# Rework of the kernel's tail: the last table's sum copies, transposes and the exactness count of the final two tiles

A Trainium2 kernel in raw Bass, reviewed for correctness before it was run.

## The reference

~~~python
import numpy as np
import jax
import jax.numpy as jnp
def _softmax(x, axis=-1):
    return jax.nn.softmax(x, axis=axis)
def _gelu(x):
    return jax.nn.gelu(x, approximate=True)
def _silu(x):
    return jax.nn.silu(x)
def _sigmoid(x):
    return jax.nn.sigmoid(x)
def _layernorm(x, axis=-1, eps=1e-05):
    m = jnp.mean(x, axis=axis, keepdims=True)
    v = jnp.var(x, axis=axis, keepdims=True)
    return (x - m) / jnp.sqrt(v + eps)
def _scatter_add(tgt, idx, src, axis=0):
    return tgt.at[idx].add(src)
def _segment_sum(src, seg, n):
    return jax.ops.segment_sum(src, seg, n)
kernel_name = 'mk_rec_standalone_d1_rec_r8_ec5f32'
def setup_inputs(seed: int=0):
    np.random.seed(seed)
    _w = jnp.asarray
    def _rec_inputs():
        import jax
        import jax.numpy as jnp
        _rk = jax.random.key(seed)
        r_x0 = jax.random.bernoulli(jax.random.fold_in(_rk, 1), 1e-05, (1024, 12500)).astype(jnp.float32)
        r_x1 = jax.random.bernoulli(jax.random.fold_in(_rk, 2), 2e-05, (1024, 6250)).astype(jnp.float32)
        r_x2 = jax.random.bernoulli(jax.random.fold_in(_rk, 3), 5e-05, (1024, 2500)).astype(jnp.float32)
        r_x3 = jax.random.bernoulli(jax.random.fold_in(_rk, 4), 0.0001, (1024, 1250)).astype(jnp.float32)
        r_x4 = jax.random.bernoulli(jax.random.fold_in(_rk, 5), 0.0002, (1024, 625)).astype(jnp.float32)
        r_x5 = jax.random.bernoulli(jax.random.fold_in(_rk, 6), 0.0005, (1024, 250)).astype(jnp.float32)
        r_x6 = jax.random.bernoulli(jax.random.fold_in(_rk, 7), 0.001, (1024, 1000)).astype(jnp.float32)
        r_x7 = jax.random.bernoulli(jax.random.fold_in(_rk, 8), 0.002, (1024, 500)).astype(jnp.float32)
        r_x8 = jax.random.bernoulli(jax.random.fold_in(_rk, 9), 0.005, (1024, 200)).astype(jnp.float32)
        r_x9 = jax.random.bernoulli(jax.random.fold_in(_rk, 10), 0.01, (1024, 100)).astype(jnp.float32)
        return (r_x0, r_x1, r_x2, r_x3, r_x4, r_x5, r_x6, r_x7, r_x8, r_x9)
    r_x0, r_x1, r_x2, r_x3, r_x4, r_x5, r_x6, r_x7, r_x8, r_x9 = _rec_inputs()
    def _L0_rec_setup():
        import jax, jax.numpy as jnp
        import numpy as np
        VOCABS = [12500, 6250, 2500, 1250, 625, 250, 1000, 500, 200, 100]
        BATCH = 1024
        EMB_DIM = 64
        key = jax.random.key(seed)
        inp = {}
        for i, v in enumerate(VOCABS):
            key, k_idx, k_w = jax.random.split(key, 3)
            idx = jax.random.randint(k_idx, (BATCH,), 0, v)
            inp[f'x{i}'] = jax.nn.one_hot(idx, v, dtype=jnp.float32)
            inp[f'w{i}'] = jax.random.normal(k_w, (v, EMB_DIM), dtype=jnp.float32) * 0.05
        return inp
    _L0_rec_all = _L0_rec_setup()
    _L0_rec_in = {k: v for k, v in _L0_rec_all.items() if k in ('w0', 'w1', 'w2', 'w3', 'w4', 'w5', 'w6', 'w7', 'w8', 'w9')}
    del _L0_rec_all
    return {'r_x0': r_x0, 'r_x1': r_x1, 'r_x2': r_x2, 'r_x3': r_x3, 'r_x4': r_x4, 'r_x5': r_x5, 'r_x6': r_x6, 'r_x7': r_x7, 'r_x8': r_x8, 'r_x9': r_x9, 'L0_rec_w0': _L0_rec_in['w0'], 'L0_rec_w1': _L0_rec_in['w1'], 'L0_rec_w2': _L0_rec_in['w2'], 'L0_rec_w3': _L0_rec_in['w3'], 'L0_rec_w4': _L0_rec_in['w4'], 'L0_rec_w5': _L0_rec_in['w5'], 'L0_rec_w6': _L0_rec_in['w6'], 'L0_rec_w7': _L0_rec_in['w7'], 'L0_rec_w8': _L0_rec_in['w8'], 'L0_rec_w9': _L0_rec_in['w9']}
def reference(r_x0, r_x1, r_x2, r_x3, r_x4, r_x5, r_x6, r_x7, r_x8, r_x9, L0_rec_w0, L0_rec_w1, L0_rec_w2, L0_rec_w3, L0_rec_w4, L0_rec_w5, L0_rec_w6, L0_rec_w7, L0_rec_w8, L0_rec_w9):
    import jax
    import jax.numpy as jnp
    def _L0_rec_ref(x0, x1, x2, x3, x4, x5, x6, x7, x8, x9, w0, w1, w2, w3, w4, w5, w6, w7, w8, w9):
        import jax, jax.numpy as jnp
        import numpy as np
        VOCABS = [12500, 6250, 2500, 1250, 625, 250, 1000, 500, 200, 100]
        BATCH = 1024
        EMB_DIM = 64
        xs = [x0, x1, x2, x3, x4, x5, x6, x7, x8, x9]
        ws = [w0, w1, w2, w3, w4, w5, w6, w7, w8, w9]
        embs = [jnp.dot(x, w) for x, w in zip(xs, ws)]
        emb_sum = embs[0]
        q_emb = jnp.dot(xs[0] ** 2, ws[0] ** 2)
        for i in range(1, len(xs)):
            emb_sum = emb_sum + embs[i]
            q_emb = q_emb + jnp.dot(xs[i] ** 2, ws[i] ** 2)
        fm_ans = 0.5 * (emb_sum ** 2 - q_emb)
        return jnp.concatenate([fm_ans] + embs, axis=-1)
    y = _L0_rec_ref(r_x0, r_x1, r_x2, r_x3, r_x4, r_x5, r_x6, r_x7, r_x8, r_x9, L0_rec_w0, L0_rec_w1, L0_rec_w2, L0_rec_w3, L0_rec_w4, L0_rec_w5, L0_rec_w6, L0_rec_w7, L0_rec_w8, L0_rec_w9)
    return y
_drawn_inputs = setup_inputs
def setup_inputs(seed=0):
    import zlib
    import numpy as np
    out = dict(_drawn_inputs(seed))
    spreads = {}
    factors = {}
    for name, (base, spread) in spreads.items():
        noise = np.random.default_rng([zlib.crc32(name.encode()), seed]).standard_normal(out[name].shape)
        drawn = base * np.exp(spread * noise) if base else spread * noise
        out[name] = jnp.asarray(drawn.astype(out[name].dtype))
    for name, factor in factors.items():
        out[name] = (out[name] * factor).astype(out[name].dtype)
    return out
~~~

## The kernel before

This version passed the check below.

~~~python
from contextlib import ExitStack
import concourse.bass as bass
from concourse import mybir
ALU = mybir.AluOpType
ACT = mybir.ActivationFunctionType
F32 = mybir.dt.float32
F32R = mybir.dt.float32r
U32 = mybir.dt.uint32
U8 = mybir.dt.uint8
BF16 = mybir.dt.bfloat16
I32 = mybir.dt.int32
P = 128
D = 64
BATCH = 1024
NB = BATCH // P
HALF = BATCH // 2
VOCABS = [12500, 6250, 2500, 1250, 625, 250, 1000, 500, 200, 100]
NT = len(VOCABS)
TILES = [-(-v // P) for v in VOCABS]
TAIL = [-(-(v - P * (tiles - 1)) // 16) * 16 if tiles > 1 else P for v, tiles in zip(VOCABS, TILES)]
H = "halves"
FULL = [2, 2, 2, 2]
ORDER = [
    (8, [[1, 1]]),
    (9, [[1]]),
    (5, [[1, 1]]),
    (4, [[2, 2, 1]]),
    (7, [[2, 1, 1]]),
    (3, [[2, 2, 2], [2, 1, 1]]),
    (1, [FULL] * 6 + [[1]]),
    (6, [[2, 2, 2, 1, 1]]),
    (0, [FULL] * 12 + [[1, 1]]),
    (2, [FULL, [2, 1, 1, 1, 1], [1, 1, 1, 1, H]]),
]
LAST = ORDER[-1][0]
CHUNK = max(FULL)
GROUP = sum(FULL)
LOAD = 4
RING = 20
LANDS = 16
SETS = 5
WHOLES = 3
PAIRS = 4
AHEAD = 3
COPY_AFTER, TURN_AFTER, TAKE_AFTER = 1, 2, 4
PROBE = 1.0 + 2.0 ** -20
class Chunk:
    def __init__(self, k, table, tile, n, at, half=None):
        self.k, self.table, self.tile, self.n, self.at = k, table, tile, n, at
        self.halves = (0, 1) if half is None else (half,)
        self.first, self.width = (half or 0) * HALF, len(self.halves) * HALF
        self.tail = tile + n == TILES[table]
        self.group = self.count = None
class Load:
    def __init__(self, i, table, tile, n, first, width, at):
        self.i, self.table, self.tile, self.n, self.at = i, table, tile, n, at
        self.first, self.width, self.length = first, width, n * width
        self.tail = tile + n == TILES[table]
        self.land, self.turn = i % LANDS, i // LANDS
class Count:
    def __init__(self, c, loads, chunks):
        self.c, self.loads, self.chunks = c, loads, chunks
        self.at, self.length = loads[0].at, sum(load.length for load in loads)
        for chunk in chunks:
            chunk.count = self
class Group:
    def __init__(self, g, place, table, tile, sizes, k):
        self.g, self.place, self.table, self.tile = g, place, table, tile
        self.whole, self.pair = g % WHOLES, g % PAIRS
        self.chunks, at = [], 0
        for n in sizes:
            if n == H:
                n = 2
                for half in range(2):
                    self.chunks.append(Chunk(k + len(self.chunks), table, tile + at, 1, at, half))
            else:
                self.chunks.append(Chunk(k + len(self.chunks), table, tile + at, n, at))
            at += n
        for chunk in self.chunks:
            chunk.group = self
        self.tiles, self.end = at, k + len(self.chunks)
        self.before = P - TAIL[table] if tile + at == TILES[table] > 1 else 0
        self.loads = 1 + (self.tiles > 1) + 1 if self.before else 1
def plan():
    groups, k = [], 0
    for n, (table, lists) in enumerate(ORDER):
        tile = 0
        for sizes in lists:
            groups.append(Group(len(groups), n, table, tile, sizes, k))
            k, tile = groups[-1].end, tile + groups[-1].tiles
        assert tile == TILES[table] and lists[-1][-1] == (H if table == LAST else 1)
    return groups
GROUPS = plan()
CHUNKS = [chunk for group in GROUPS for chunk in group.chunks]
NGROUPS, NCHUNKS = len(GROUPS), len(CHUNKS)
def plan_counts():
    lists = []
    for group in GROUPS:
        joined = []
        for chunk in group.chunks:
            most = 2 if group.table == LAST else LOAD
            if joined and (chunk.tail or sum(c.n for c in joined) + chunk.n > most or
                           len(chunk.halves) < len(joined[0].halves)):
                lists.append(joined)
                joined = []
            joined.append(chunk)
        lists.append(joined)
    loads, counts, at = [], [], 0
    for chunks in lists:
        one = chunks[0]
        if len(one.halves) == 1:
            parts = [(one.tile, 1), (one.tile + 1, 1)]
        elif one.table == LAST:
            parts = [(chunk.tile, chunk.n) for chunk in chunks]
        else:
            parts = [(one.tile, sum(chunk.n for chunk in chunks))]
        length = sum(n for _, n in parts) * BATCH
        at = 0 if at + length > RING * BATCH else at
        own = []
        for first in range(0, BATCH, one.width):
            for i, (tile, n) in enumerate(parts):
                here = at + first + sum(m for _, m in parts[:i]) * BATCH
                own.append(Load(len(loads) + len(own), one.table, tile, n, first, one.width, here))
        at += length
        counts.append(Count(len(counts), own, chunks))
        place = own[0].at
        for chunk in chunks:
            chunk.place, place = place, place + chunk.n * chunk.width
            chunk.load = max((load for load in own if load.at < place), key=lambda load: load.at)
        for load in own:
            load.count = counts[-1]
        loads += own
    counts[-1].loads.sort(key=lambda load: load.at)
    for load in loads:
        had = [other.count for other in loads[:load.i] if other.land == load.land or
               other.at < load.at + load.length and load.at < other.at + other.length]
        load.free = max([count.c + 1 for count in had] + [0])
    return loads, counts
LOADS, COUNTS = plan_counts()
FINAL = COUNTS.pop()
NCOUNTS = len(COUNTS)
BEGIN = [min(g.chunks[0].k for g in GROUPS if g.place == n) for n in range(NT)]
END = [max(g.end for g in GROUPS if g.place == n) for n in range(NT)]
W_LOADS = [sum(other.loads for other in GROUPS[:group.g + 1] if other.whole == group.whole)
           for group in GROUPS]
FLAG_MAX = P * sum(TILES) * BATCH
def due(k, after):
    return [n for n in range(NT - 1) if min(END[n] - 1 + after, NCHUNKS - 1) == k]
def rec_kernel(nc, xs, ws, out):
    x_dram = [x[0:P * (n - 1)].rearrange("(p t) b -> p (t b)", p=P) if n > 1 else None
              for n, x in zip(TILES, xs)]
    x_end = [x[max(P * (n - 2) + rows, 0):P * (n - 1) + rows] for n, rows, x in zip(TILES, TAIL, xs)]
    w_dram = [w.rearrange("(p t) d -> p (t d)", p=P) for w in ws]
    with ExitStack() as ctx:
        def sb(name, shape, dt):
            return ctx.enter_context(nc.sbuf_tensor(name, shape, dt))
        def sem(name):
            return ctx.enter_context(nc.semaphore(name))
        sums = ctx.enter_context(nc.psum_tensor("sums", [P, NB, 512], F32))
        x_ring = sb("x_ring", [P, RING * BATCH], F32)
        is_set = [sb(f"is_set{i}", [P, CHUNK * BATCH], F32R) for i in range(SETS)]
        is_one = [sb(f"is_one{i}", [P, LOAD * BATCH], U8) for i in range(2)]
        one_counts = sb("one_counts", [P, NCOUNTS], F32)
        set_counts = sb("set_counts", [P, NCHUNKS + 1], F32)
        one_sum = sb("one_sum", [P, 1], F32)
        set_sum = sb("set_sum", [P, 1], F32)
        odd_sum = sb("odd_sum", [P, 1], F32)
        inexact = sb("inexact", [P, 1], F32)
        minus_ones = sb("minus_ones", [P, 1], BF16)
        flag_sum = sb("flag_sum", [1, 1], F32)
        odd_flag = sb("odd_flag", [1, 1], I32)
        ones = sb("ones", [P, 1], F32)
        identity = sb("identity", [P, P], F32)
        probe = sb("probe", [P, 1], F32)
        probe_high = sb("probe_high", [P, 1], F32R)
        whole = [sb(f"whole{i}", [P, 2, GROUP, D], F32) for i in range(WHOLES)]
        high = [sb(f"high{i}", [P, GROUP, 2 * D], F32R) for i in range(PAIRS)]
        low = [sb(f"low{i}", [P, GROUP, 2 * D], F32R) for i in range(PAIRS)]
        turned = [sb(f"turned{i}", [P, BATCH], F32) for i in range(2)]
        total = sb("total", [P, BATCH], F32)
        weight = sb("weight", [P, 1], F32)
        results = sb("results", [P, NT + 1, NB, D], F32)
        w_landed = [sem(f"w_landed{i}") for i in range(WHOLES)]
        x_landed = [sem(f"x_landed{s}") for s in range(LANDS)]
        x_multiplied = sem("x_multiplied")
        ones_counted = sem("ones_counted")
        set_counted = sem("set_counted")
        squared = sem("squared")
        high_ready = sem("high_ready")
        probe_ready = sem("probe_ready")
        parts_ready = sem("parts_ready")
        constants = sem("constants")
        unit_ready = sem("unit_ready")
        sums_copied = sem("sums_copied")
        sums_turned = sem("sums_turned")
        emb_copied = sem("emb_copied")
        added = sem("added")
        total_turned = sem("total_turned")
        total_weighted = sem("total_weighted")
        squared_sum = sem("squared_sum")
        fm_ready = sem("fm_ready")
        sums_counted = sem("sums_counted")
        pieces_ready = sem("pieces_ready")
        half_multiplied = sem("half_multiplied")
        masked = sem("masked")
        flag_added = sem("flag_added")
        odd_summed = sem("odd_summed")
        flag_ready = sem("flag_ready")
        stored = sem("stored")
        gx_landed = sem("gx_landed")
        gw_landed = sem("gw_landed")
        gz_landed = sem("gz_landed")
        gx_ready = sem("gx_ready")
        g_multiplied = sem("g_multiplied")
        g_added = sem("g_added")
        g_chain = sem("g_chain")
        g_done = sem("g_done")
        block = ctx.enter_context(nc.Block())
        def in_ring(at, length):
            return x_ring[:, at:at + length]
        def upper(words):
            return words.bitcast(BF16).rearrange("p (e h) -> p e h", h=2)[:, :, 1]
        def part_of(group, part):
            return part[group.pair][:, 0:group.tiles, :].rearrange("p t (m d) -> p m t d", m=2)
        def summing(n, half):
            return 2 * (n % 2) + half
        def turning(n):
            return sums[:, 4 + n % 2, :].rearrange("p (b d) -> p b d", d=D)
        turned_total = sums[:, 6:8, :].rearrange("p a (b m d) -> p (a b) m d", m=2, d=D)
        last_ones = is_one[NCOUNTS % 2][:, :].bitcast(BF16)
        flag_terms = turned[(NT - 1) % 2][0:1, 0:HALF]
        pieces = results[:, 0, :, :].rearrange("p b d -> p (b d)")[:, 0:6 * D].rearrange(
            "p (i e) -> p i e", i=3)
        halves = (slice(0, NB // 2), slice(NB // 2, NB))
        half_squared = turned[NT % 2][:, 0:NB * D].rearrange("p (b d) -> p b d", d=D)
        g_total = in_ring(2 * BATCH, 2 * NB * D).rearrange("p (b m d) -> p b m d", m=2, d=D)
        g_weights = in_ring(4 * BATCH, 2 * D).rearrange("p (m d) -> p m d", m=2)
        @block.sync
        def _(sp):
            free = 0
            for load in LOADS:
                if load.free > free:
                    free = load.free
                    sp.wait_ge(ones_counted, free)
                    sp.wait_ge(set_counted, COUNTS[free - 1].chunks[-1].k + 1)
                at = load.tile * BATCH + load.first
                sp.dma_start(in_ring(load.at, load.length),
                             x_end[load.table][:, load.first:load.first + load.width] if load.tail else
                             x_dram[load.table][:, at:at + load.length]
                             ).then_inc(x_landed[load.land], 16)
            for n, (t, _) in enumerate(ORDER[:-1]):
                sp.wait_ge(emb_copied, n + 1)
                sp.dma_start(out[t + 1], results[:, t + 1, :, :]).then_inc(stored, 16)
            for half, blocks in enumerate(halves):
                sp.wait_ge(fm_ready, half + 1)
                sp.dma_start(out[0][:, blocks, :], results[:, 0, blocks, :]).then_inc(stored, 16)
            sp.wait_ge(flag_ready, 1)
            odd = sp.value_load(odd_flag[0:1, 0:1], min_val=0, max_val=FLAG_MAX)
            sp.wait_ge(stored, 16 * (NT + 2))
            with sp.If(odd != 0):
                base = zeros = 0
                for t in range(NT):
                    end, rows = TILES[t] - 1, TAIL[t]
                    if end:
                        with sp.Fori(0, end) as i:
                            sp.wait_ge(g_multiplied, base + i + 1)
                            sp.dma_start(in_ring(0, BATCH), x_dram[t][:, bass.ds(i * BATCH, BATCH)]
                                         ).then_inc(gx_landed, 16)
                            sp.dma_start(g_weights[:, 0, :], w_dram[t][:, bass.ds(i * D, D)]
                                         ).then_inc(gw_landed, 16)
                    sp.wait_ge(g_multiplied, base + end + 1)
                    sp.dma_start(in_ring(0, BATCH), x_end[t]).then_inc(gx_landed, 16)
                    w_end, before = w_dram[t][:, end * D:TILES[t] * D], P - rows if end else 0
                    if before:
                        sp.dma_start(g_weights[0:before, 0, :], w_end[rows:P]).then_inc(gz_landed, 16)
                        zeros += 1
                        sp.wait_ge(gz_landed, 16 * zeros)
                    sp.dma_start(g_weights[before:P, 0, :], w_end[0:P - before]).then_inc(gw_landed, 16)
                    base += TILES[t]
                sp.wait_ge(g_done, 1)
                for n in range(NT + 1):
                    sp.dma_start(out[n], results[:, n, :, :]).then_inc(stored, 16)
                sp.wait_ge(stored, 16 * (NT + 2) + 16 * (NT + 1))
        @block.scalar
        def _(act):
            def load_w(group):
                if group.g >= WHOLES:
                    act.wait_ge(parts_ready, group.g - WHOLES + 1)
                at, w, landed = group.tile * D, w_dram[group.table], w_landed[group.whole]
                straight = group.tiles - 1 if group.before else group.tiles
                if straight:
                    act.dma_start(whole[group.whole][:, 0, 0:straight, :], w[:, at:at + straight * D]
                                  ).then_inc(landed, 16)
                if group.before:
                    before, rows = group.before, P - group.before
                    end = whole[group.whole][:, 0, straight, :]
                    w_end = w[:, at + straight * D:at + group.tiles * D]
                    act.dma_start(end[before:P], w_end[0:rows]).then_inc(landed, 16)
                    act.dma_start(end[0:before], w_end[rows:P]).then_inc(landed, 16)
            def square(group):
                act.wait_ge(w_landed[group.whole], 16 * W_LOADS[group.g])
                w = whole[group.whole][:, :, 0:group.tiles, :]
                nc.scalar.activation(w[:, 1], w[:, 0], ACT.Square).then_inc(squared, 1)
            def count_set(chunk):
                act.wait_ge(x_landed[chunk.load.land], 16 * (chunk.load.turn + 1))
                if chunk.k >= SETS:
                    act.wait_ge(x_multiplied, chunk.k - SETS + 1)
                length = chunk.n * chunk.width
                nc.scalar.activation(
                    is_set[chunk.k % SETS][:, 0:length], in_ring(chunk.place, length).bitcast(U32),
                    ACT.Sign, accum_out=set_counts[:, chunk.k:chunk.k + 1]).then_inc(set_counted, 1)
            def copy_sums(n):
                act.wait_ge(x_multiplied, END[n])
                if n >= 2:
                    act.wait_ge(sums_turned, n - 1)
                    act.wait_ge(added, n - 1)
                at = summing(n, 0)
                nc.scalar.activation(turned[n % 2][:, :].rearrange("p (a b) -> p a b", a=2),
                                     sums[:, at:at + 2, :], ACT.Copy).then_inc(sums_copied, 1)
            def copy_emb(n, t):
                act.wait_ge(sums_turned, n + 1)
                nc.scalar.activation(results[:, t + 1, :, :], turning(n), ACT.Copy
                                     ).then_inc(emb_copied, 1)
            for group in GROUPS[:AHEAD]:
                load_w(group)
            act.wait_ge(constants, 8)
            for group in GROUPS[:AHEAD - 1]:
                square(group)
            for group in GROUPS:
                for c, chunk in enumerate(group.chunks):
                    count_set(chunk)
                    if c == min(1, len(group.chunks) - 1):
                        if group.g + AHEAD < NGROUPS:
                            load_w(GROUPS[group.g + AHEAD])
                    if c == min(2, len(group.chunks) - 1) and group.g + AHEAD - 1 < NGROUPS:
                        square(GROUPS[group.g + AHEAD - 1])
                    for n in due(chunk.k, COPY_AFTER):
                        copy_sums(n)
                    for n in due(chunk.k, TAKE_AFTER):
                        copy_emb(n, ORDER[n][0])
            for load in FINAL.loads[2:]:
                act.wait_ge(x_landed[load.land], 16 * (load.turn + 1))
            act.wait_ge(x_multiplied, NCHUNKS - SETS + 1)
            nc.scalar.activation(is_set[NCHUNKS % SETS][:, 0:BATCH],
                                 in_ring(FINAL.at + BATCH, BATCH).bitcast(U32), ACT.Sign,
                                 accum_out=set_counts[:, NCHUNKS:]).then_inc(set_counted, 1)
            n = NT - 1
            act.wait_ge(sums_turned, n)
            for half, blocks in enumerate(halves):
                act.wait_ge(added, n + half + 1)
                nc.scalar.activation(turned[n % 2][:, half * HALF:(half + 1) * HALF],
                                     sums[:, summing(n, half), :], ACT.Copy).then_inc(sums_copied, 1)
                act.wait_ge(total_turned, half + 1)
                nc.scalar.activation(half_squared[:, blocks, :], turned_total[:, blocks, 0, :], ACT.Square,
                                     scale=0.5).then_inc(squared_sum, 1)
            act.wait_ge(sums_turned, NT)
            nc.scalar.activation(results[:, LAST + 1, :, :], turning(n), ACT.Copy).then_inc(emb_copied, 1)
            act.wait_ge(emb_copied, NT)
            act.dma_start(out[LAST + 1], results[:, LAST + 1, :, :]).then_inc(stored, 16)
            act.wait_ge(odd_summed, 1)
            nc.scalar.activation(flag_terms, sums[0:1, summing(NT - 2, 0), :], ACT.Copy,
                                 accum_out=flag_sum[:, :]).then_inc(flag_added, 1)
            act.wait_ge(flag_added, 1)
            nc.scalar.activation(odd_flag[:, :], flag_sum[:, :], ACT.Copy).then_inc(flag_ready, 1)
        @block.gpsimd
        def _(pool):
            pool.wait_ge(constants, 8)
            nc.gpsimd.affine_select(identity[:, :], identity[:, :], [[-1, P]], ALU.is_equal, 0.0, base=0,
                                    channel_multiplier=1).then_inc(unit_ready, 1)
            nc.gpsimd.tensor_copy(probe_high[:, :], probe[:, :]).then_inc(probe_ready, 1)
            def weigh():
                pool.wait_ge(added, NT - 1)
                nc.gpsimd.tensor_scalar(total[:, :], total[:, :], weight[:, 0:1], None, ALU.mult
                                        ).then_inc(total_weighted, 1)
            adds_after = {}
            for n in range(NT - 1):
                ready = min(END[n] - 1 + COPY_AFTER, NCHUNKS - 1)
                at = min(CHUNKS[ready].group.g + AHEAD - 1, NGROUPS - 1)
                adds_after[at] = adds_after.get(at, []) + [n]
            for group in GROUPS:
                g = group.g
                w, first = whole[group.whole][:, :, 0:group.tiles, :], part_of(group, high)
                pool.wait_ge(squared, g + 1)
                if g >= PAIRS:
                    pool.wait_ge(x_multiplied, GROUPS[g - PAIRS].end)
                if g == NGROUPS - 1:
                    nc.gpsimd.tensor_copy(pieces[:, 0, :].rearrange("p (m d) -> p m d", m=2),
                                          whole[group.whole][:, :, group.tiles - 1, :]
                                          ).then_inc(pieces_ready, 1)
                nc.gpsimd.tensor_copy(first, w).then_inc(high_ready, 1)
                pool.wait_ge(high_ready, g + 1)
                nc.gpsimd.tensor_tensor(part_of(group, low), w, first.bitcast(F32),
                                        ALU.subtract).then_inc(parts_ready, 1)
                if g == NGROUPS - 1:
                    for i in range(2):
                        pool.wait_ge(pieces_ready, i + 1)
                        nc.gpsimd.tensor_tensor(pieces[:, i + 1, :], pieces[:, i, :], upper(pieces[:, i, :]),
                                                ALU.subtract).then_inc(pieces_ready, 1)
                for n in adds_after.get(g, []):
                    pool.wait_ge(sums_copied, n + 1)
                    if n:
                        pool.wait_ge(added, n)
                        nc.gpsimd.tensor_tensor(total[:, :], total[:, :], turned[n % 2][:, :], ALU.add
                                                ).then_inc(added, 1)
                    else:
                        nc.gpsimd.tensor_copy(total[:, :], turned[n % 2][:, :]).then_inc(added, 1)
            weigh()
            for half in range(2):
                for load in FINAL.loads[2 * half:2 * half + 2]:
                    pool.wait_ge(x_landed[load.land], 16 * (load.turn + 1))
                pool.wait_ge(ones_counted, NCOUNTS - 1)
                nc.gpsimd.tensor_scalar(last_ones[:, half * BATCH:(half + 1) * BATCH],
                                        in_ring(FINAL.at + half * BATCH, BATCH), 1.0, None, ALU.is_equal
                                        ).then_inc(masked, 1)
        @block.tensor
        def _(pe):
            def multiply(chunk):
                group, n = chunk.group, chunk.group.place
                pe.wait_ge(set_counted, chunk.k + 1)
                if chunk.k == BEGIN[n] and n >= 2:
                    pe.wait_ge(sums_copied, n - 1)
                x = is_set[chunk.k % SETS]
                for t in range(chunk.n):
                    for part in (low, high):
                        w = part[group.pair][:, chunk.at + t, :]
                        first = chunk.k == BEGIN[n] and t == 0 and part is low
                        for half in chunk.halves:
                            at = t * chunk.width + half * HALF - chunk.first
                            last = nc.tensor.matmul(sums[:, summing(n, half), :], w,
                                                    x[:, at:at + HALF], start=first, stop=False,
                                                    skip_group_check=True)
                last.then_inc(x_multiplied, 1)
            def multiply_last(half):
                load = FINAL.loads[2 + half]
                pe.wait_ge(x_landed[load.land], 16 * (load.turn + 1))
                pe.wait_ge(pieces_ready, 3)
                for i in range(3):
                    last = nc.tensor.matmul(sums[:, summing(NT - 1, half), :], upper(pieces[:, i, :]),
                                            upper(in_ring(load.at, HALF)), start=False, stop=False,
                                            skip_group_check=True)
                return last
            def turn(n, blocks):
                for b in range(blocks.start, blocks.stop):
                    last = nc.tensor.transpose(turning(n)[:, b, :], turned[n % 2][0:D, b * P:(b + 1) * P],
                                               identity[0:D, 0:D])
                return last
            pe.wait_ge(constants, 8)
            pe.wait_ge(unit_ready, 1)
            for group in GROUPS:
                pe.wait_ge(parts_ready, group.g + 1)
                for chunk in group.chunks:
                    if chunk.k == NCHUNKS - 1:
                        multiply_last(0).then_inc(half_multiplied, 1)
                        multiply_last(1)
                    multiply(chunk)
                    for n in due(chunk.k, TURN_AFTER):
                        pe.wait_ge(sums_copied, n + 1)
                        if n >= 2:
                            pe.wait_ge(emb_copied, n - 1)
                        turn(n, slice(0, NB)).then_inc(sums_turned, 1)
            n = NT - 1
            for half, blocks in enumerate(halves):
                pe.wait_ge(added, n + half + 1)
                for b in range(blocks.start, blocks.stop):
                    last = nc.tensor.transpose(turned_total[:, b, :, :], total[:, b * P:(b + 1) * P],
                                               identity[:, :])
                last.then_inc(total_turned, 1)
            pe.wait_ge(emb_copied, n - 1)
            for half, blocks in enumerate(halves):
                pe.wait_ge(sums_copied, n + half + 1)
                last = turn(n, blocks)
            last.then_inc(sums_turned, 1)
            flag = sums[0:1, summing(NT - 2, 0), :]
            for i in range(4):
                pe.wait_ge(masked, i // 2 + 1)
                nc.tensor.matmul(flag, minus_ones[:, :], last_ones[:, i * HALF:(i + 1) * HALF], start=i == 0,
                                 stop=False, skip_group_check=True)
            pe.wait_ge(sums_counted, 4)
            nc.tensor.matmul(flag[:, 0:1], inexact[:, :], ones[:, 0:1], start=False, stop=False,
                             skip_group_check=True)
            nc.tensor.matmul(flag[:, 0:1], odd_sum[:, :], ones[:, 0:1], start=False, stop=True,
                             skip_group_check=True).then_inc(odd_summed, 1)
            pe.wait_ge(flag_ready, 1)
            odd = pe.value_load(odd_flag[0:1, 0:1], min_val=0, max_val=FLAG_MAX)
            with pe.If(odd != 0):
                with pe.Fori(0, sum(TILES)) as i:
                    pe.wait_ge(gx_landed, 16 * (i + 1))
                    pe.wait_ge(gw_landed, 16 * (i + 1))
                    pe.wait_ge(gx_ready, 2 * (i + 1))
                    for b in range(NB):
                        block_b = slice(b * P, (b + 1) * P)
                        nc.tensor.matmul(sums[:, b, 0:D], in_ring(0, BATCH)[:, block_b],
                                         g_weights[:, 0, :], start=True, stop=True,
                                         skip_group_check=True)
                        last = nc.tensor.matmul(sums[:, b, D:2 * D], in_ring(BATCH, BATCH)[:, block_b],
                                                g_weights[:, 1, :], start=False, stop=True,
                                                skip_group_check=True)
                    last.then_inc(g_multiplied, 1)
        @block.vector
        def _(dve):
            nc.vector.memset(ones[:, :], 1.0).then_inc(constants, 1)
            nc.vector.memset(identity[:, :], 1.0).then_inc(constants, 1)
            nc.vector.memset(minus_ones[:, :], -1.0).then_inc(constants, 1)
            nc.vector.memset(probe[:, :], PROBE).then_inc(constants, 1)
            nc.vector.memset(weight[0:D, :], 1.0).then_inc(constants, 1)
            nc.vector.memset(weight[D:, :], 0.5).then_inc(constants, 1)
            nc.vector.memset(one_counts[:, :], 0.0).then_inc(constants, 1)
            nc.vector.memset(set_counts[:, :], 0.0).then_inc(constants, 1)
            dve.wait_ge(constants, 8)
            def count_ones(at, length, c):
                if c >= 2:
                    dve.wait_ge(ones_counted, c - 1)
                nc.vector.tensor_scalar(
                    is_one[c % 2][:, 0:length], in_ring(at, length), 1.0, None, ALU.is_equal, ALU.add,
                    accum_out=one_counts[:, c:c + 1]).then_inc(ones_counted, 1)
            dve.wait_ge(probe_ready, 1)
            nc.vector.tensor_scalar(inexact[:, :], probe_high[:, :].bitcast(F32), 1.0, None, ALU.not_equal
                                    ).then_inc(sums_counted, 1)
            for count in COUNTS:
                for load in count.loads:
                    dve.wait_ge(x_landed[load.land], 16 * (load.turn + 1))
                count_ones(count.at, count.length, count.c)
            n = NT - 1
            dve.wait_ge(total_weighted, 1)
            for half in range(2):
                if half == 0:
                    dve.wait_ge(half_multiplied, 1)
                else:
                    dve.wait_ge(x_multiplied, NCHUNKS)
                at = slice(half * HALF, (half + 1) * HALF)
                nc.vector.scalar_tensor_tensor(out=total[:, at], in0=sums[:, summing(n, half), :],
                                               scalar=weight[:, 0:1], in1=total[:, at], op0=ALU.mult,
                                               op1=ALU.add).then_inc(added, 1)
                if half == 0:
                    dve.wait_ge(ones_counted, NCOUNTS)
                    nc.vector.tensor_reduce(one_sum[:, :], one_counts[:, :], mybir.AxisListType.X, ALU.add
                                            ).then_inc(sums_counted, 1)
            dve.wait_ge(set_counted, NCHUNKS + 1)
            nc.vector.tensor_reduce(set_sum[:, :], set_counts[:, :], mybir.AxisListType.X, ALU.add
                                    ).then_inc(sums_counted, 1)
            dve.wait_ge(sums_counted, 3)
            nc.vector.tensor_tensor(odd_sum[:, :], set_sum[:, :], one_sum[:, :], ALU.subtract
                                    ).then_inc(sums_counted, 1)
            for half, blocks in enumerate(halves):
                dve.wait_ge(squared_sum, half + 1)
                nc.vector.scalar_tensor_tensor(out=results[:, 0, blocks, :], in0=half_squared[:, blocks, :],
                                               scalar=2.0, in1=turned_total[:, blocks, 1, :],
                                               op0=ALU.mult, op1=ALU.subtract).then_inc(fm_ready, 1)
            dve.wait_ge(flag_ready, 1)
            odd = dve.value_load(odd_flag[0:1, 0:1], min_val=0, max_val=FLAG_MAX)
            with dve.If(odd != 0):
                steps = [0]
                def g_link(ins):
                    ins.then_inc(g_chain, 1)
                    steps[0] += 1
                    dve.wait_ge(g_chain, steps[0])
                emb_sum, q_total, fm = g_total[:, :, 0, :], g_total[:, :, 1, :], results[:, 0, :, :]
                dve.wait_ge(stored, 16 * (NT + 2))
                nc.vector.nop().then_inc(g_multiplied, 1)
                g_link(nc.vector.memset(g_total[:, :, :, :], 0.0))
                base = 0
                for t in range(NT):
                    emb = results[:, t + 1, :, :]
                    g_link(nc.vector.memset(emb, 0.0))
                    def add_tile(i):
                        dve.wait_ge(gx_landed, 16 * (base + i + 1))
                        dve.wait_ge(gw_landed, 16 * (base + i + 1))
                        x, w = in_ring(0, BATCH), g_weights[:, 0, :]
                        nc.vector.tensor_tensor(in_ring(BATCH, BATCH), x, x, ALU.mult
                                                ).then_inc(gx_ready, 1)
                        nc.vector.tensor_tensor(g_weights[:, 1, :], w, w, ALU.mult).then_inc(gx_ready, 1)
                        dve.wait_ge(g_multiplied, base + i + 2)
                        nc.vector.tensor_tensor(emb, emb, sums[:, :, 0:D], ALU.add)
                        nc.vector.tensor_tensor(q_total, q_total, sums[:, :, D:2 * D], ALU.add
                                                ).then_inc(g_added, 1)
                        dve.wait_ge(g_added, base + i + 1)
                    if TILES[t] > 1:
                        with dve.Fori(0, TILES[t] - 1) as i:
                            add_tile(i)
                    add_tile(TILES[t] - 1)
                    base += TILES[t]
                    g_link(nc.vector.tensor_tensor(emb_sum, emb_sum, emb, ALU.add))
                g_link(nc.vector.tensor_tensor(fm, emb_sum, emb_sum, ALU.mult))
                g_link(nc.vector.tensor_tensor(fm, fm, q_total, ALU.subtract))
                nc.vector.tensor_scalar(fm, fm, 0.5, None, ALU.mult).then_inc(g_done, 1)
def kernel(**inputs):
    import numpy as _np
    import concourse.bacc as _bacc
    from concourse.bass_utils import run_bass_kernel_spmd as _run
    nc = _bacc.Bacc("TRN2", target_bir_lowering=False, num_devices=1)
    arrays, xs, ws = {}, [], []
    for i, (tiles, rows) in enumerate(zip(TILES, TAIL)):
        x, w = _np.asarray(inputs[f"r_x{i}"]), _np.asarray(inputs[f"L0_rec_w{i}"])
        full = P * (tiles - 1)
        x = _np.pad(x.T, ((0, full + rows - VOCABS[i]), (0, 0)))
        w = _np.pad(w, ((0, full + P - VOCABS[i]), (0, 0)))
        w = _np.concatenate([w[:full].reshape(P, tiles - 1, D), w[full:].reshape(P, 1, D)], 1)
        for name, a, aps in ((f"in_x{i}_dram", x, xs), (f"in_w{i}_dram", w.reshape(P * tiles, D), ws)):
            a = _np.ascontiguousarray(a)
            arrays[name] = a
            aps.append(nc.dram_tensor(name, a.shape, F32, kind="ExternalInput").ap())
    out = nc.dram_tensor("out_0_dram", (NT + 1, P, NB, D), F32, kind="ExternalOutput").ap()
    rec_kernel(nc, xs, ws, out)
    r = _run(nc, [arrays], core_ids=[0])
    got = r.results[0]["out_0_dram"]
    return _np.ascontiguousarray(got.transpose(2, 1, 0, 3).reshape(BATCH, (NT + 1) * D))
~~~

## The change

The tail after the last matmul is shortened. ScalarE copies the last table's sums as soon as TensorE has finished each half, without first waiting for VectorE's add into `total`, and TensorE turns each half of the embedding right after that half of the total. The count of ones in the very last x tile moves from GpSimd and two of the four mask matmuls to VectorE's `count_ones`, in an extra column of `one_counts`. GpSimd then masks only the other final tile, and the flag needs two mask matmuls.

~~~diff
--- before.py
+++ after.py
@@ -159,9 +159,9 @@
         sums = ctx.enter_context(nc.psum_tensor("sums", [P, NB, 512], F32))
         x_ring = sb("x_ring", [P, RING * BATCH], F32)
         is_set = [sb(f"is_set{i}", [P, CHUNK * BATCH], F32R) for i in range(SETS)]
         is_one = [sb(f"is_one{i}", [P, LOAD * BATCH], U8) for i in range(2)]
-        one_counts = sb("one_counts", [P, NCOUNTS], F32)
+        one_counts = sb("one_counts", [P, NCOUNTS + 1], F32)
         set_counts = sb("set_counts", [P, NCHUNKS + 1], F32)
         one_sum = sb("one_sum", [P, 1], F32)
         set_sum = sb("set_sum", [P, 1], F32)
         odd_sum = sb("odd_sum", [P, 1], F32)
@@ -345,12 +345,17 @@
                                  in_ring(FINAL.at + BATCH, BATCH).bitcast(U32), ACT.Sign,
                                  accum_out=set_counts[:, NCHUNKS:]).then_inc(set_counted, 1)
             n = NT - 1
             act.wait_ge(sums_turned, n)
-            for half, blocks in enumerate(halves):
-                act.wait_ge(added, n + half + 1)
+            act.wait_ge(added, n - 1)
+            for half in range(2):
+                if half == 0:
+                    act.wait_ge(half_multiplied, 1)
+                else:
+                    act.wait_ge(x_multiplied, NCHUNKS)
                 nc.scalar.activation(turned[n % 2][:, half * HALF:(half + 1) * HALF],
                                      sums[:, summing(n, half), :], ACT.Copy).then_inc(sums_copied, 1)
+            for half, blocks in enumerate(halves):
                 act.wait_ge(total_turned, half + 1)
                 nc.scalar.activation(half_squared[:, blocks, :], turned_total[:, blocks, 0, :], ACT.Square,
                                      scale=0.5).then_inc(squared_sum, 1)
             act.wait_ge(sums_turned, NT)
@@ -404,15 +409,13 @@
                                                 ).then_inc(added, 1)
                     else:
                         nc.gpsimd.tensor_copy(total[:, :], turned[n % 2][:, :]).then_inc(added, 1)
             weigh()
-            for half in range(2):
-                for load in FINAL.loads[2 * half:2 * half + 2]:
-                    pool.wait_ge(x_landed[load.land], 16 * (load.turn + 1))
-                pool.wait_ge(ones_counted, NCOUNTS - 1)
-                nc.gpsimd.tensor_scalar(last_ones[:, half * BATCH:(half + 1) * BATCH],
-                                        in_ring(FINAL.at + half * BATCH, BATCH), 1.0, None, ALU.is_equal
-                                        ).then_inc(masked, 1)
+            for load in FINAL.loads[:2]:
+                pool.wait_ge(x_landed[load.land], 16 * (load.turn + 1))
+            pool.wait_ge(ones_counted, NCOUNTS - 1)
+            nc.gpsimd.tensor_scalar(last_ones[:, 0:BATCH], in_ring(FINAL.at, BATCH), 1.0, None, ALU.is_equal
+                                    ).then_inc(masked, 1)
         @block.tensor
         def _(pe):
             def multiply(chunk):
                 group, n = chunk.group, chunk.group.place
@@ -458,22 +461,21 @@
                         if n >= 2:
                             pe.wait_ge(emb_copied, n - 1)
                         turn(n, slice(0, NB)).then_inc(sums_turned, 1)
             n = NT - 1
+            pe.wait_ge(emb_copied, n - 1)
             for half, blocks in enumerate(halves):
                 pe.wait_ge(added, n + half + 1)
                 for b in range(blocks.start, blocks.stop):
                     last = nc.tensor.transpose(turned_total[:, b, :, :], total[:, b * P:(b + 1) * P],
                                                identity[:, :])
                 last.then_inc(total_turned, 1)
-            pe.wait_ge(emb_copied, n - 1)
-            for half, blocks in enumerate(halves):
                 pe.wait_ge(sums_copied, n + half + 1)
                 last = turn(n, blocks)
             last.then_inc(sums_turned, 1)
             flag = sums[0:1, summing(NT - 2, 0), :]
-            for i in range(4):
-                pe.wait_ge(masked, i // 2 + 1)
+            pe.wait_ge(masked, 1)
+            for i in range(2):
                 nc.tensor.matmul(flag, minus_ones[:, :], last_ones[:, i * HALF:(i + 1) * HALF], start=i == 0,
                                  stop=False, skip_group_check=True)
             pe.wait_ge(sums_counted, 4)
             nc.tensor.matmul(flag[:, 0:1], inexact[:, :], ones[:, 0:1], start=False, stop=False,
@@ -506,21 +508,24 @@
             nc.vector.memset(weight[D:, :], 0.5).then_inc(constants, 1)
             nc.vector.memset(one_counts[:, :], 0.0).then_inc(constants, 1)
             nc.vector.memset(set_counts[:, :], 0.0).then_inc(constants, 1)
             dve.wait_ge(constants, 8)
-            def count_ones(at, length, c):
+            def count_ones(at, length, c, to=0):
                 if c >= 2:
                     dve.wait_ge(ones_counted, c - 1)
                 nc.vector.tensor_scalar(
-                    is_one[c % 2][:, 0:length], in_ring(at, length), 1.0, None, ALU.is_equal, ALU.add,
+                    is_one[c % 2][:, to:to + length], in_ring(at, length), 1.0, None, ALU.is_equal, ALU.add,
                     accum_out=one_counts[:, c:c + 1]).then_inc(ones_counted, 1)
             dve.wait_ge(probe_ready, 1)
             nc.vector.tensor_scalar(inexact[:, :], probe_high[:, :].bitcast(F32), 1.0, None, ALU.not_equal
                                     ).then_inc(sums_counted, 1)
             for count in COUNTS:
                 for load in count.loads:
                     dve.wait_ge(x_landed[load.land], 16 * (load.turn + 1))
                 count_ones(count.at, count.length, count.c)
+            for load in FINAL.loads[2:]:
+                dve.wait_ge(x_landed[load.land], 16 * (load.turn + 1))
+            count_ones(FINAL.at + BATCH, BATCH, NCOUNTS, 2 * BATCH)
             n = NT - 1
             dve.wait_ge(total_weighted, 1)
             for half in range(2):
                 if half == 0:
@@ -531,9 +536,9 @@
                 nc.vector.scalar_tensor_tensor(out=total[:, at], in0=sums[:, summing(n, half), :],
                                                scalar=weight[:, 0:1], in1=total[:, at], op0=ALU.mult,
                                                op1=ALU.add).then_inc(added, 1)
                 if half == 0:
-                    dve.wait_ge(ones_counted, NCOUNTS)
+                    dve.wait_ge(ones_counted, NCOUNTS + 1)
                     nc.vector.tensor_reduce(one_sum[:, :], one_counts[:, :], mybir.AxisListType.X, ALU.add
                                             ).then_inc(sums_counted, 1)
             dve.wait_ge(set_counted, NCHUNKS + 1)
             nc.vector.tensor_reduce(set_sum[:, :], set_counts[:, :], mybir.AxisListType.X, ALU.add
~~~

## The check

The check is the build for the chip, then a run in the instruction-level simulator with its race detector on. The run must end, and the outputs must be finite and agree with the reference within bounds. The ways it can end:

A. it passes
B. a data race: two accesses to the same memory (SBUF, PSUM or DRAM) that nothing orders, a PSUM bank conflict among them
C. a semaphore race: a wait that different increments can meet, or an increment or clear that is not ordered with a wait and can change what the wait sees
D. deadlock or hang: instructions wait on each other for ever, whether the build finds the cycle, the simulator stops, or the run times out
E. NaN or inf turns up in an output or on the way
F. wrong values: finite, but they differ from the reference by more than the check allows
G. a read of memory that was never written or still holds another tile's data, or an access out of bounds
H. the build refuses the kernel: no space, an operand or instruction that the hardware rules do not allow, or a check of the builder such as low-precision accumulation
I. the chip stops the program with an error

## The review, before the run

Sizes used below: NT = 10, NCHUNKS = 112, NCOUNTS = 64 after `FINAL` is popped. The last table is n = 9, so `summing(9, half)` is PSUM bank 2 or 3.

**PSUM banks 2 and 3 (least trust).**
- VectorE reads `in0=sums[:, summing(n, half), :]` after `half_multiplied` 1 or `x_multiplied` 112, plus `total_weighted`.
- ScalarE reads the same slice in `nc.scalar.activation(turned[n % 2]...)`. It used to wait for `added, n + half + 1`, which is 10 and 11, the increments of exactly those VectorE reads.
- ScalarE now waits only for `added` 8, `sums_turned` 9 and the same TensorE semaphores.
- VectorE does not wait for `sums_copied` 10 or 11, and ScalarE meets `added` 10 only through `total_turned`, after both copies. Nothing orders the two reads in either half, and one increment can release both engines.
- Both are reads, so no bytes are corrupted in an ordinary memory model. The Trainium skill's PSUM page, however, counts ScalarE-read against VectorE-read on one bank and quadrant as a collision. Both operands span all 128 partitions, so no quadrant separates them.
- The old code had no unordered pair of engines on one bank. The doubt left is whether the detector counts two reads.

**Other PSUM banks.**
- `turned_total` halves are banks 6 and 7, and `turning(9)` is bank 5. `pe.wait_ge(emb_copied, n - 1)` now precedes the interleaved loop, so bank 5 is free of `copy_emb(7)`.
- ScalarE's Square of bank 6 can overlap TensorE only on banks 0, 5 and 7. VectorE's read of bank 6 waits for `squared_sum`.
- The flag in bank 0 follows `sums_copied` 9. Safe.

**`turned`.**
- Writing `turned[1]` needs GpSimd's add of n = 7, which is `added` 8 = n - 1, and TensorE's turn of n = 7. Both are waited for.
- `half_squared` in `turned[0]` needs GpSimd's add of n = 8. That is reached through `total_weighted`, `added` 10 and `total_turned`. Safe.

**Final tiles.**
- `FINAL.loads` sorted by address is tile 18 halves 0 and 1, then tile 19 halves 0 and 1.
- GpSimd waits for `[:2]` and reads `FINAL.at`. VectorE waits for `[2:]` and reads `FINAL.at + BATCH`. These match.
- No later load reuses those landing semaphores, and the other readers of tile 19 only read.

**`is_one[0]`.**
- GpSimd's `last_ones[:, 0:BATCH]` is bytes 0–2047, and VectorE writes bytes 2048–3071 of 4096. They are disjoint.
- Both wait for `ones_counted` 63, so count 62, the previous writer of this buffer, has finished.

**Counts.**
- `ones_counted` reaches 65, and the reduce waits for `NCOUNTS + 1`. Column 64 is zeroed by the full memset.
- `masked` is incremented once and waited for once.
- `sums_copied` reaches 10 and 11, which is what TensorE waits for. `added` is 9 from GpSimd, then 2 from VectorE, ordered by `total_weighted`.
- `stored` still totals 12 DMAs.

**Deadlock.**
- The early copies depend only on finished matmuls, earlier turns and GpSimd's add of n = 7. VectorE's extra count depends on loads gated by `free` ≤ 64, never on the new count. TensorE's `sums_copied` waits precede nothing those copies need. No cycle.

**Flag and numerics.**
- Tile 18 ones are subtracted by two mask matmuls, and tile 19 ones through `one_sum`. The set counts are unchanged. The total is still zero for 0/1 inputs, so the fallback stays off.
- The embedding and FM arithmetic are unchanged.

**Space.**
- `one_counts` grows from 256 to 260 bytes per partition. Large buffers take 210,944 bytes. The small ones bring the total to about 212.6 KB with 32-byte rounding, against about 212,800. It is tight but appears to fit.

Chances: A 40, B 54, C 1, D 1, E 0, F 1, G 1, H 2, I 0.

Forecast: B.

## The result

The version failed with a data race.

~~~text
PsumBankConflict: PSUM bank conflict (core 0): Activation READ(sums) and the earlier DVE READ(sums) both use PSUM bank 2, partitions 0-31, and nothing orders them: the earlier instruction is DVE instruction #75 and engine Activation is only synchronized with DVE instructions through #65. Two engines may not access one 2048-byte PSUM bank within the same 32-partition quadrant at the same time, reads included and whether or not their bytes overlap (here partitions 0-127 on DVE and 0-127 on Activation): the bank is one single-ported RAM per partition and the hardware does not arbitrate. On trn2 the NEFF runs to completion and NRT reports TRAINIUM_NC_ERROR_TYPE_PSUM_COLLISION (NRT_EXEC_COMPLETED_WITH_ERR, code 1004), a colliding read can return corrupted data and a colliding Activation or DVE write is mostly dropped; measured for every pairing of a PE write, an Activation read or write and a DVE read or write in one block, clean across quadrants and across banks. Order the two with a semaphore wait, or put them on different banks. (neuron-cc's scheduler fences such pairs, in a pass concourse does not run; Tile serializes the accesses to each PSUM bank.)
Prior Instruction I-2532 : DVE TensorScalarPtr wait:S[half_multiplied]>=1 out=[dt.float32@total_set:[[1024, 128], [1, 512]]] in=[dt.float32@sums_set+1024:[[4096, 128], [1, 512]], dt.float32@weight_set:[[1, 128], [1, 1]], dt.float32@total_set:[[1024, 128], [1, 512]]] op0=AluOpType.mult reverse0=False op1=AluOpType.add reverse1=False apply_transpose=False is_tensor_scalar_addr=False is_scalar_tensor_tensor=True is_tensor_tensor_scan=False negate_second_output=False  update:S[added]++1
Current Instruction I-994 : ACT Activation wait:S[half_multiplied]>=1 out=[dt.float32@turned1_set:[[1024, 128], [1, 512]]] in=[dt.float32@sums_set+1024:[[4096, 128], [1, 512]], 0, 1, 0] func=ActivationFunctionType.Copy  update:S[sums_copied]++1
~~~

## The repair

A later version passed the same check. Against the failing version:

~~~diff
--- before.py
+++ after.py
@@ -346,15 +346,10 @@
                                  accum_out=set_counts[:, NCHUNKS:]).then_inc(set_counted, 1)
             n = NT - 1
             act.wait_ge(sums_turned, n)
-            act.wait_ge(added, n - 1)
-            for half in range(2):
-                if half == 0:
-                    act.wait_ge(half_multiplied, 1)
-                else:
-                    act.wait_ge(x_multiplied, NCHUNKS)
+            for half, blocks in enumerate(halves):
+                act.wait_ge(added, n + half + 1)
                 nc.scalar.activation(turned[n % 2][:, half * HALF:(half + 1) * HALF],
                                      sums[:, summing(n, half), :], ACT.Copy).then_inc(sums_copied, 1)
-            for half, blocks in enumerate(halves):
                 act.wait_ge(total_turned, half + 1)
                 nc.scalar.activation(half_squared[:, blocks, :], turned_total[:, blocks, 0, :], ACT.Square,
                                      scale=0.5).then_inc(squared_sum, 1)
~~~

## Why

**The fault.** Two engines read the last table's PSUM sums, and nothing orders the two reads. For the last table n = 9, so `summing(n, half)` is 2 * (9 % 2) + half, which is bank 2 for half 0 and bank 3 for half 1.

TensorE finishes bank 2 with `multiply_last(0).then_inc(half_multiplied, 1)`. That one increment now releases two readers:
- VectorE runs the `scalar_tensor_tensor` with `in0=sums[:, summing(n, half), :]` after `dve.wait_ge(half_multiplied, 1)`.
- ScalarE runs the Copy of `sums[:, summing(n, half), :]` into `turned[n % 2]` after its own new `act.wait_ge(half_multiplied, 1)`.

The message shows this pair. Both instructions carry `wait:S[half_multiplied]>=1`, and both read `sums_set+1024`, which is element 2 * 512 and so the start of bank 2.

**The counts.** VectorE issues 8 memsets, the `inexact` comparison, 64 counts in the `COUNTS` loop and one extra count. That is 74 instructions, so the half-0 `scalar_tensor_tensor` is the 75th, which fits the tool's #75 if waits are not counted. In the same numbering #65 is the 56th count, the latest VectorE work that ScalarE is known to follow.

The new `act.wait_ge(added, n - 1)` asks for `added` 8. GpSimd alone raises `added` to 9, one for each of the first nine tables, so this wait says nothing about VectorE's reads, which bring 10 and 11. In the other direction VectorE never waits for `sums_copied` 10 or 11. ScalarE is first tied to `added` 10 through `total_turned`, which it waits for after both copies.

By the same reading half 1 has the same gap on bank 3. Both engines wait there for `x_multiplied` of `NCHUNKS`, 112. The tool reported only bank 2, so the half-1 conflict is not run.

**The repair.** The line that cures it is the restored `act.wait_ge(added, n + half + 1)`. It asks for 10 and then 11, the increments attached to the two VectorE instructions that read banks 2 and 3. ScalarE's read of each bank therefore starts after VectorE's has completed. This is a real order between the accesses and does not merely quiet the checker.

The removed waits are covered by it. VectorE waits for `half_multiplied` or `x_multiplied` before it increments, and `added` 10 lies beyond `added` 8.

Putting the copy and the Square back into one loop belongs to the restored form, but it is not what orders the reads. The same waits inside the split loops should cure it too (not run).

The rest of the change stays in the version that passes, so it did not cause the fault: VectorE's extra count with its wider `one_counts`, the single GpSimd mask, the two flag matmuls, and TensorE's interleaved transposes.

**Not settled.** The evidence does not show how far the two reads would overlap in time, or how much of the tail's gain is lost. An order the other way, with VectorE waiting for `sums_copied`, was not run.

## On a chip

Yes, if the two reads overlap in time: the Trainium skill's page "PSUM — Partial Sum Buffer" reports that a ScalarE read and a VectorE read of one bank and quadrant raised the collision error on every measured execute, and that colliding readers mostly got wrong data. The run would finish with status 1004, and `total` or `turned` could hold wrong sums. This rests on the skill page and the tool message; this kernel was not run on a chip.

## The review in hindsight

The review was right. The deciding step was to ask of the new copies not only what makes their data ready, but who else reads the same bank: "Nothing orders the two reads in either half, and one increment can release both engines." It also saw that the waits taken out, `added` 10 and 11, were "exactly those VectorE reads", and that `total_turned` came too late to help.

One flaw is in the weight given. "The doubt left is whether the detector counts two reads" left 40 for a pass, although the PSUM page the review had just cited includes reads against reads and both operands span all four quadrants. With the missing order proved from the code, little was left to support a pass.

## What to carry to other kernels

When a wait is replaced by an earlier one to start an engine sooner, list every access that the old wait ordered, including reads by other engines, and not only the producer of the data. In PSUM two reads by ScalarE and VectorE of one bank and quadrant need an order, or different banks. Two consumers on different engines released by the same producer semaphore are unordered unless one also waits for the other, directly or through a third engine. Check which engine makes each increment: a lower count on the same semaphore may come from another engine.
